# A change to a kernel

A Trainium2 kernel in raw Bass. Each change is traced through the code before it is run; then its result is given, and at the end why.

## The inputs

From the reference program:

~~~python
kernel_name = 'mk_early_fusion_d2_tok_img512_r4_bf597b'
~~~

The reference program's inputs, by name, type and shape:

~~~text
x: float32 [16, 3, 196, 196]
txt: float32 [16, 128, 128]
L0_tok_W: float32 [128, 588]
L0_tok_b: float32 [128]
L0_tok_token: float32 [1, 128]
L0_tok_pos: float32 [197, 128]
L0_attn_Wq: float32 [128, 128]
L0_attn_Wk: float32 [128, 128]
L0_attn_Wv: float32 [128, 128]
L0_attn_W1: float32 [16, 256]
L0_attn_b1: float32 [16]
L0_attn_W2: float32 [1, 16]
L0_attn_b2: float32 [1]
L0_ffn_router_w: float32 [128, 8]
L0_ffn_router_b: float32 [8]
L0_ffn_W1: float32 [8, 128, 512]
L0_ffn_b1: float32 [8, 512]
L0_ffn_W2: float32 [8, 512, 128]
L0_ffn_b2: float32 [8, 128]
L1_attn_mask: bool [512, 512]
L1_attn_padding_mask: bool [4, 512]
L1_attn_wq: float32 [128, 128]
L1_attn_bq: float32 [128]
L1_attn_wk: float32 [128, 128]
L1_attn_bk: float32 [128]
L1_attn_wv: float32 [128, 128]
L1_attn_bv: float32 [128]
L1_attn_wg: float32 [128, 128]
L1_attn_bg: float32 [128]
L1_attn_wo: float32 [128, 128]
L1_attn_bo: float32 [128]
L1_attn_fc1_w: float32 [512, 128]
L1_attn_fc1_b: float32 [512]
L1_attn_fc2_w: float32 [128, 512]
L1_attn_fc2_b: float32 [128]
L1_attn_ln_ffn_g: float32 [512]
L1_attn_ln_ffn_b: float32 [512]
L1_attn_n0_g: float32 [128]
L1_attn_n0_b: float32 [128]
L1_attn_n1_g: float32 [128]
L1_attn_n1_b: float32 [128]
L1_ffn_gate_w: float32 [16, 128]
L1_ffn_expert_bias: float32 [16]
L1_ffn_shared_gate_up: float32 [256, 128]
L1_ffn_shared_down: float32 [128, 128]
L1_ffn_expert_gate_up: float32 [16, 256, 128]
L1_ffn_expert_down: float32 [16, 128, 128]
~~~

## The kernel

This version passes the check below. Parts that the changes do not touch are left out, as marked.

~~~python
import math
from contextlib import ExitStack
import numpy as np
import concourse.bass as bass
from concourse import mybir
FP32 = mybir.dt.float32
U32 = mybir.dt.uint32
ALU = mybir.AluOpType
ACT = mybir.ActivationFunctionType
AX = mybir.AxisListType
B = 16
D = 128
N_PATCH, S_IMG, S_TXT = 14, 197, 128
S = S_IMG + S_TXT
P = 128
NC = (S + P - 1) // P
SP = NC * P
LAST = S - (NC - 1) * P
ROWS = [P] * (NC - 1) + [LAST]
KT, KR = 5, 118
E0, F0 = 8, 512
FC = F0 // P
E1, F1 = 16, 128
NH, HD = 8, 16
AH = 16
QG = P // AH
NG = (S + QG - 1) // QG
FF = 512
EPS = 1e-5
SCALE = 1.0 / math.sqrt(D)
NTH = 12
SLOTS = {(2, 1): (0, 6), (3, 0): (6, 12), (3, 1): (12, 18), (4, 0): (18, 24), (4, 1): (24, 30), (5, 0): (30, 36), (5, 1): (36, NG)}
class Signal:
    def __init__(self, sem, per, start=0):
        self.sem, self.per, self.start = sem, per, start
    def at(self, b, k):
        return b * self.per + k + self.start
def need(eng, sig, b, k, alone=None):
    v = sig.at(b, k)
    if not (isinstance(v, int) and v <= 0):
        eng.wait_ge(sig.sem, v)
        if alone is not None:
            eng.sem_inc(alone.sem, 1)
class Chain:
    def __init__(self, eng, sig, b):
        self.eng, self.sig, self.b, self.n = eng, sig, b, 0
    def __call__(self, ins):
        self.n += 1
        ins.then_inc(self.sig.sem, 1)
        self.eng.wait_ge(self.sig.sem, self.sig.at(self.b, self.n))
    def end(self, per):
        assert self.n == per, (self.n, per)
        return per
def program(nc, t, out, stop=None):
    ctx = ExitStack()
    with ctx:
        def sb(name, shape, dt=FP32):
            return ctx.enter_context(nc.sbuf_tensor(name, shape, dt))
        def signal(name, per=1, start=0):
            return Signal(ctx.enter_context(nc.semaphore(name)), per, start)
        h_all = sb("h_all", [P, B * SP])
        OW = D + NH
        v_all = sb("v_all", [P, B * SP])
        src_d = nc.dram_tensor("src_d", (B, P, SP), FP32, kind="Internal").ap()
        g_d = nc.dram_tensor("g_d", (B, P, SP), FP32, kind="Internal").ap()
        o_d = nc.dram_tensor("o_d", (B, P, NC * OW), FP32, kind="Internal").ap()
# ... lines 67 to 113 left out
        xTm = sb("xTm", [P, SP])
        combm = sb("combm", [P, NC, E1])
        combT = sb("combT", [E0, SP])
        cst = sb("cst", [P, NC, 6]); cmv = sb("cmv", [P, NC, 2]); cve = sb("cve", [P, NC]); crs = sb("crs", [P, NC])
        banks = [ctx.enter_context(nc.psum_tensor(f"bank{i}", [P, 512], FP32)) for i in range(8)]
# ... lines 119 to 124 left out
        def h3(b):
            return h_all[:, bass.ds(b * SP, SP)].rearrange("p (c d) -> p c d", c=NC)
        def h1(b, c):
            return h_all[:, bass.ds(b * SP + c * P, P)]
        def row(x, b):
            return x[bass.ds(b, 1)].rearrange("a p n -> (a p) n")
        def token_stats(x, st, mv, link):
            nc.vector.sem_inc(waited.sem, 1)
            for c in range(NC):
                last = nc.vector.bn_stats(st[:, c, :], x[c])
            link(last)
            nc.vector.sem_inc(waited.sem, 1)
            for c in range(NC):
                last = nc.vector.bn_aggr(mv[:, c, :], st[:, c, :])
            link(last)
        with ExitStack() as l0:
            def sb0(name, shape, dt=FP32):
                return l0.enter_context(nc.sbuf_tensor(name, shape, dt))
# ... lines 143 to 158 left out
            wsum = sb0("wsum", [P, NC]); winv = sb0("winv", [P, NC]); wt = sb0("wt", [P, NC, 2])
            eq = sb0("eq", [P, 2, NC, E0]); cp = sb0("cp", [P, 2, NC, E0])
            sc_ps, h_ps, y_ps, r_ps = banks[2:4], banks[4:6], banks[6], banks[7]
            misc_full, misc_free = signal("misc_full", 14), signal("misc_free", 14)
# ... lines 163 to 166 left out
            nmax_ok, exp_ok = signal("nmax_ok"), signal("exp_ok")
            lg_ok, ex_ok, comb_ok, in_ok = signal("lg_ok"), signal("ex_ok"), signal("comb_ok"), signal("in_ok")
            hid_full, hid_ok = signal("hid_full", E0 * FC), signal("hid_ok", E0 * FC, 2)
            y_full, y_free = signal("y_full", E0, 2), signal("y_free", E0, 1)
            a_chain = signal("a_chain", 17)
            l0_done = signal("l0_done")
# ... lines 173 to 226 left out
            def _(pool):
# ... lines 228 to 233 left out
                nc.gpsimd.affine_select(out=ident[:], in_=ident[:], compare_op=ALU.not_equal, fill=1.0, base=0,
                                        pattern=[[-1, P]], channel_multiplier=1).then_inc(consts.sem, 1)
                def step(att, ret):
                    if ret is not None:
                        need(pool, rvar_ok, ret, 1)
                        nc.gpsimd.tensor_tensor(rs_r[:], ve_r[:], neghalf[:, 0:NC], ALU.pow).then_inc(rrstd_ok.sem, 1)
                    if att is not None:
                        need(pool, var_ok, att, 1)
                        nc.gpsimd.tensor_tensor(rs[:], ve[:], neghalf[:, 0:NC], ALU.pow).then_inc(rstd_ok.sem, 1)
                    if ret is not None:
                        need(pool, src_ok, ret, 1, waited)
                        pool.dma_start(row(src_d, ret), src_st[:]).then_inc(src_saved.sem, 16)
                        need(pool, kvg_ok, ret, 1, waited)
                        pool.dma_start(row(g_d, ret), g_st[:].rearrange("p c d -> p (c d)")).then_inc(g_saved.sem, 16)
                        nc.gpsimd.tensor_copy(v_all[:, bass.ds(ret * SP, SP)].rearrange("p (c d) -> p c d", c=NC), v_st[:, :, 0:D])\
                            .then_inc(v_saved.sem, 1)
                        need(pool, o_ok, ret, 1, waited)
                        pool.dma_start(row(o_d, ret), o_st[:]).then_inc(o_saved.sem, 16)
                    if att is not None:
                        need(pool, var_ok, att, 2)
                        nc.gpsimd.tensor_tensor(rs[:], ve[:], neghalf[:, 0:NC], ALU.pow).then_inc(rstd_ok.sem, 1)
                    if ret is not None:
                        for sig in (src_saved, g_saved, o_saved):
                            need(pool, sig, ret, 16)
                        need(pool, v_saved, ret, 1, parts_free)
# ... lines 259 to 268 left out
            def _(pe):
                def claim(b, n):
                    need(pe, misc_free, b, n - 1)
                    return misc[n % 2]
                def tokens(b):
                    need(pe, patch_in, b, 16)
                    m = claim(b, 0)
                    for c, rows in ((0, P), (1, S_IMG - P)):
                        for k in range(KT):
                            last = nc.tensor.matmul(m[0:rows, c * D:(c + 1) * D], patch[:, k, c * P:c * P + rows], tokw[:, k, :],
                                                    start=(k == 0), stop=(k == KT - 1))
                            if c == 1 and k == KT - 1:
                                last.then_inc(misc_full.sem, 1)
                    pe.drain().then_inc(patch_used.sem, 1)
                def transpose_x(b, n, k):
                    need(pe, xn_ok, b, k)
                    m = claim(b, n)
                    for c in range(NC):
                        last = nc.tensor.transpose(m[:, c * P:(c + 1) * P], xn[:, c * D:(c + 1) * D], ident[:])
                    last.then_inc(misc_full.sem, 1)
                def qkv(b):
                    need(pe, misc_free, b, 2)
                    for n in (2, 3):
                        m = claim(b, n)
                        nc.tensor.matmul(m[:, 0:S], wqkv[:, n - 2, :], xT[:, 0:S], start=True, stop=True).then_inc(misc_full.sem, 1)
                    m = claim(b, 4)
                    for c in range(NC):
                        last = nc.tensor.matmul(m[:, c * D:(c + 1) * D], xT[:, c * P:(c + 1) * P], wqkv[:, 2, :], start=True, stop=True)
                    last.then_inc(misc_full.sem, 1)
                def hidden(b):
                    need(pe, misc_free, b, 4)
                    m = claim(b, 5)
                    nc.tensor.matmul(m[:, 0:S], w1k[:], kT[:], start=True, stop=True)
                    for r in range(QG):
                        last = nc.tensor.matmul(m[:, S:S + NG], w1q[:, r, :], qT[:, r:r + QG * (NG - 1) + 1:QG],
                                                start=(r == 0), stop=(r == QG - 1))
                    last.then_inc(misc_full.sem, 1)
# ... lines 306 to 319 left out
                def probs_T(b):
                    need(pe, exp_ok, b, 1)
                    for kc in range(NC):
                        m = claim(b, 6 + kc)
                        for qc in range(NC):
                            last = nc.tensor.transpose(m[0:ROWS[kc], qc * P:(qc + 1) * P], pr[:, qc, kc * P:kc * P + ROWS[kc]], ident[:])
                        last.then_inc(misc_full.sem, 1)
                def weigh_values(b):
                    need(pe, misc_free, b, 9)
                    m = claim(b, 9)
                    for qc in range(NC):
                        for kc in range(NC):
                            last = nc.tensor.matmul(m[:, qc * D:(qc + 1) * D], pT[0:ROWS[kc], kc, qc * P:(qc + 1) * P],
                                                    v_sb[0:ROWS[kc], kc, :], start=(kc == 0), stop=(kc == NC - 1))
                    last.then_inc(misc_full.sem, 1)
                def router(b):
                    need(pe, misc_free, b, 11)
                    m = claim(b, 11)
                    for c in range(NC):
                        last = nc.tensor.matmul(m[:, c * E0:(c + 1) * E0], xT[:, c * P:(c + 1) * P], rw[:], start=True, stop=True)
                    last.then_inc(misc_full.sem, 1)
                def attend(b, slot):
                    if slot == (0, 0):
                        tokens(b)
                    if slot == (1, 0):
                        transpose_x(b, 1, 1)
                    if slot == (1, 1):
                        qkv(b)
                    if slot == (2, 0):
                        hidden(b)
                    if slot in SLOTS:
                        score_groups(b, *SLOTS[slot])
                    if slot == (6, 0):
                        probs_T(b)
                    if slot == (6, 1):
                        weigh_values(b)
                    if slot == (7, 0):
                        transpose_x(b, 10, 2)
                    if slot == (7, 1):
                        router(b)
                def up(b, e):
                    if e == 0:
                        need(pe, in_ok, b, 1)
                    for f in range(FC):
                        need(pe, hid_ok, b, FC * e + f - 1)
                        nc.tensor.matmul(h_ps[f % 2][:, 0:S], w1[:, e, f * P:(f + 1) * P], xTm[:, 0:S], start=True, stop=True)\
                            .then_inc(hid_full.sem, 1)
                def down(b, e):
                    need(pe, hid_ok, b, FC * (e + 1))
                    need(pe, y_free, b, e)
                    for c in range(NC):
                        for f in range(FC):
                            last = nc.tensor.matmul(y_ps[:, c * D:(c + 1) * D], hid[:, e % 2, f, c * P:(c + 1) * P], w2[:, e, f, :],
                                                    start=(f == 0), stop=(f == FC - 1))
                    last.then_inc(y_full.sem, 1)
                def biases(b):
                    need(pe, comb_ok, b, 1)
                    m = claim(b, 12)
                    for c in range(NC):
                        last = nc.tensor.transpose(m[0:E0, c * P:(c + 1) * P], combm[:, c, 0:E0], ident[:])
                    last.then_inc(misc_full.sem, 1)
                    need(pe, misc_free, b, 13)
                    m = claim(b, 13)
                    for c in range(NC):
                        last = nc.tensor.matmul(m[:, c * D:(c + 1) * D], combT[:, c * P:(c + 1) * P], b2[:], start=True, stop=True)
                    last.then_inc(misc_full.sem, 1)
                def retain(b, slot):
                    if slot == (0, 1):
                        need(pe, src_ok, b, 1)
                        need(pe, r_free, b, 0)
                        for c in range(NC):
                            last = nc.tensor.transpose(r_ps[:, c * P:(c + 1) * P], src_st[:, c * D:(c + 1) * D], ident[:])
                        last.then_inc(r_full.sem, 1)
                    for c in range(NC):
                        if slot == (c + 1, 1):
                            need(pe, r_free, b, c + 1)
                            nc.tensor.matmul(r_ps[:, 0:3 * D], srcT[:, c * P:(c + 1) * P], wkvg[:], start=True, stop=True).then_inc(r_full.sem, 1)
                    if slot == (4, 1):
                        need(pe, r_free, b, 4)
                        nc.tensor.matmul(r_ps[:, 0:S], wq1[:], srcT[:, 0:S], start=True, stop=True)
                        for c in range(NC):
                            last = nc.tensor.matmul(r_ps[:, S:S + D + 1], k_st[0:ROWS[c], c, :], v_st[0:ROWS[c], c, :],
                                                    start=(c == 0), stop=(c == NC - 1))
                        last.then_inc(r_full.sem, 1)
                    if slot == (5, 1):
                        need(pe, r_free, b, 5)
                        for c in range(NC):
                            last = nc.tensor.matmul(r_ps[:, c * OW:(c + 1) * OW], qrT[:, c * P:(c + 1) * P], kv_st[:], start=True, stop=True)
                        last.then_inc(r_full.sem, 1)
                slots = [(e, k) for e in range(E0) for k in range(2)]
                pe.sem_inc(y_full.sem, y_full.start)
                pe.wait_ge(w_tok.sem, 16 * 5)
                pe.wait_ge(consts.sem, 2)
                pe.wait_ge(w_att.sem, 16 * (4 * QG + 4))
                pe.wait_ge(consts_v.sem, 2)
                for slot in slots:
                    attend(0, slot)
                pe.wait_ge(w_moe.sem, 16 * 4)
                pe.wait_ge(w_l1.sem, 16 * 23)
                def step(moe, att, ret):
                    for e in range(E0):
                        if moe is not None:
                            up(moe, e)
                            if e == 0:
                                biases(moe)
                        for k in range(2):
                            if k == 1 and moe is not None:
                                down(moe, e)
                            if att is not None:
                                attend(att, (e, k))
                            if ret is not None:
                                retain(ret, (e, k))
                step(0, 1, None)
                with pe.Fori(0, B - 2) as b:
                    step(b + 1, b + 2, b)
                step(B - 1, None, B - 2)
                step(None, None, B - 1)
                pe.drain().then_inc(l0_done.sem, 1)
            @block.scalar
            def _(act):
                def attend(b, slot):
                    for ahead in {(2, 0): [(2, 1)], (2, 1): [(3, 0)], (3, 0): [(3, 1)], (3, 1): [(4, 0)], (4, 0): [(4, 1)],
                                  (4, 1): [(5, 0)], (5, 0): [(5, 1)]}.get(slot, []):
                        for g in range(*SLOTS[ahead]):
                            if g == 0:
                                need(act, hbias_ok, b, 1)
                            if g >= NTH:
                                need(act, est_ok, b, g - NTH + 1)
                            else:
                                need(act, est_ok, b, 0)
                            nc.scalar.activation(th[:, g % NTH, :], hk[:], ACT.Tanh, bias=hq[:, g:g + 1]).then_inc(tanh_ok.sem, 1)
                    if slot == (6, 0):
                        need(act, nmax_ok, b, 1)
                        need(act, misc_free, b, 0)
                        for c in range(NC):
                            last = nc.scalar.activation(pr[:, c, :], sc[:, c, :], ACT.Exp, bias=nmax[:, c:c + 1], accum_out=rsum[:, c:c + 1])
                        last.then_inc(exp_ok.sem, 1)
                    if slot == (7, 1):
                        need(act, lg_ok, b, 1)
                        nc.scalar.activation(ex[:], lg[:], ACT.Exp).then_inc(ex_ok.sem, 1)
                def gelu(b, e):
                    need(act, y_full, b, e - 1)
                    for f in range(FC):
                        need(act, hid_full, b, FC * e + f + 1)
                        nc.scalar.activation(hid[:, e % 2, f, 0:S], h_ps[f % 2][:, 0:S], ACT.Gelu, bias=b1[:, e * FC + f:e * FC + f + 1])\
                            .then_inc(hid_ok.sem, 1)
                slots = [(e, k) for e in range(E0) for k in range(2)]
                act.sem_inc(hid_ok.sem, hid_ok.start)
                act.wait_ge(consts_v.sem, 2)
                for slot in slots:
                    attend(0, slot)
                act.wait_ge(w_moe.sem, 16 * 4)
                for e in range(E0):
                    gelu(0, e)
                    attend(1, (e, 0))
                    attend(1, (e, 1))
                with act.Fori(1, B - 1) as b:
                    for e in range(E0):
                        gelu(b, e)
                        attend(b + 1, (e, 0))
                        attend(b + 1, (e, 1))
                for e in range(E0):
                    gelu(B - 1, e)
            @block.vector
            def _(dve):
                dve.sem_inc(y_free.sem, y_free.start)
                nc.vector.memset(h_all[64:P, :], 0.0).then_inc(consts_v.sem, 1)
                nc.vector.memset(ones[:], 1.0)
                nc.vector.memset(qT[:, S:SP], 0.0)
                nc.vector.memset(qTs[:, S:SP], 0.0)
                nc.vector.memset(qrT[:, S:SP], 0.0)
                nc.vector.memset(v_st[:], 1.0)
                dve.sem_inc(r_free.sem, r_free.start)
                nc.vector.memset(hid[:], 0.0).then_inc(consts_v.sem, 1)
                dve.wait_ge(w_tok.sem, 16 * 5)
                nc.vector.tensor_tensor(base[:, 0, :], base[:, 0, :], base_add[:, 0, :], ALU.add)
                nc.vector.tensor_tensor(base[0:S_IMG - P, 1, :], base[0:S_IMG - P, 1, :], base_add[0:S_IMG - P, 1, :], ALU.add)\
                    .then_inc(consts_v.sem, 1)
                dve.wait_ge(consts_v.sem, 3)
                dve.wait_ge(txt_in.sem, 32)
                dve.wait_ge(consts.sem, 2)
                dve.wait_ge(w_att.sem, 16 * (4 * QG + 4))
                def evict(b, n):
                    need(dve, misc_full, b, n + 1)
                    return misc[n % 2]
                def normalise(b, k, link):
                    token_stats([h1(b, c) for c in range(NC)], st, mv, link)
                    nc.vector.tensor_scalar(ve[:], mv[:, :, 1], EPS, None, ALU.add).then_inc(var_ok.sem, 1)
                    need(dve, rstd_ok, b, k + 1)
                    for c in range(NC):
                        last = nc.vector.tensor_scalar(xn[:, c * D:(c + 1) * D], h1(b, c), mv[:, c, 0:1], rs[:, c:c + 1],
                                                       ALU.subtract, ALU.mult)
                    last.then_inc(xn_ok.sem, 1)
                def attend(b, slot, link):
                    if slot == (0, 0):
                        m = evict(b, 0)
                        nc.vector.tensor_tensor(h1(b, 0), m[:, 0:D], base[:, 0, :], ALU.add)
                        rows = S_IMG - P
                        last = nc.vector.tensor_tensor(h_all[0:rows, bass.ds(b * SP + P, P)], m[0:rows, D:2 * D], base[0:rows, 1, :], ALU.add)
                        last.then_inc(misc_free.sem, 1)
                        need(dve, misc_free, b, 1)
                        normalise(b, 0, link)
                    if slot == (1, 0):
                        m = evict(b, 1)
                        nc.vector.tensor_copy(xT[:], m[:, 0:SP]).then_inc(misc_free.sem, 1)
                    if slot == (1, 1):
                        m = evict(b, 2)
                        nc.vector.tensor_copy(qT[:, 0:S], m[:, 0:S])
                        nc.vector.tensor_scalar(qTs[:, 0:S], m[:, 0:S], SCALE, None, ALU.mult).then_inc(misc_free.sem, 1)
                        m = evict(b, 3)
                        nc.vector.tensor_copy(kT[:], m[:, 0:S]).then_inc(misc_free.sem, 1)
                        m = evict(b, 4)
                        nc.vector.tensor_copy(v_sb[:].rearrange("p c d -> p (c d)"), m[:, 0:SP]).then_inc(misc_free.sem, 1)
                    if slot == (2, 0):
                        m = evict(b, 5)
                        need(dve, tanh_ok, b, 0)
                        nc.vector.tensor_copy(hk[:], m[:, 0:S])
                        nc.vector.tensor_scalar(hq[:], m[:, S:S + NG], hb1[:], None, ALU.add).then_inc(misc_free.sem, 1)
                        need(dve, misc_free, b, 6)
                        dve.sem_inc(hbias_ok.sem, 1)
                    for c, at in ((0, (3, 1)), (1, (5, 0)), (2, (6, 0))):
                        if slot == at:
                            need(dve, est_ok, b, min(16 * (c + 1), NG))
                            need(dve, exp_ok, b, 0)
                            nc.vector.tensor_scalar(sc[:, c, :], sc_ps[c % 2][:, 0:S], b2a[:], None, ALU.add, ALU.max,
                                                    accum_out=smax[:, c:c + 1]).then_inc(sc_free.sem, 1)
                    if slot == (6, 0):
                        need(dve, sc_free, b, NC)
                        nc.vector.tensor_scalar(nmax[:], smax[:], -1.0, None, ALU.mult).then_inc(nmax_ok.sem, 1)
                        for kc in range(NC):
                            m = evict(b, 6 + kc)
                            nc.vector.tensor_copy(pT[0:ROWS[kc], kc, :], m[0:ROWS[kc], 0:SP]).then_inc(misc_free.sem, 1)
                    if slot == (6, 1):
                        need(dve, exp_ok, b, 1)
                        link(nc.vector.reciprocal(rinv[:], rsum[:]))
                        m = evict(b, 9)
                        for c in range(NC):
                            last = nc.vector.scalar_tensor_tensor(h1(b, c), m[:, c * D:(c + 1) * D], rinv[:, c:c + 1], h1(b, c), ALU.mult, ALU.add)
                        last.then_inc(misc_free.sem, 1)
                        need(dve, misc_free, b, 10)
                        normalise(b, 1, link)
                    if slot == (7, 0):
                        m = evict(b, 10)
                        nc.vector.tensor_copy(xT[:], m[:, 0:SP]).then_inc(misc_free.sem, 1)
                    if slot == (7, 1):
                        need(dve, y_full, b, 0)
                        need(dve, misc_free, b, 11)
                        nc.vector.tensor_copy(xTm[:], xT[:]).then_inc(in_ok.sem, 1)
                        route(b, link)
                def bc(x, n):
                    return x.unsqueeze(2).broadcast_to([P, NC, n])
                def route(b, link):
                    m = evict(b, 11)
                    m3 = m[:, 0:NC * E0].rearrange("p (c e) -> p c e", c=NC)
                    rb3 = rb[:].unsqueeze(1).broadcast_to([P, NC, E0])
                    nc.vector.tensor_tensor(lg[:], m3, rb3, ALU.add).then_inc(misc_free.sem, 1)
                    need(dve, misc_free, b, 12)
                    link(nc.vector.tensor_reduce(lmax[:], lg[:], AX.X, ALU.max))
                    nc.vector.tensor_tensor(lg[:], lg[:], bc(lmax[:], E0), ALU.subtract).then_inc(lg_ok.sem, 1)
                    need(dve, ex_ok, b, 1)
                    link(nc.vector.tensor_reduce(esum[:], ex[:], AX.X, ALU.add))
                    link(nc.vector.reciprocal(einv[:], esum[:]))
                    link(nc.vector.tensor_tensor(prob[:], ex[:], bc(einv[:], E0), ALU.mult))
                    dve.sem_inc(waited.sem, 1)
                    for c in range(NC):
                        last = nc.vector.max(top[:, c, :], prob[:, c, :])
                    link(last)
                    dve.sem_inc(waited.sem, 1)
                    for c in range(NC):
                        last = nc.vector.max_index(tidx[:, c, :], top[:, c, :], prob[:, c, :])
                    link(last)
                    nc.vector.tensor_copy(tidf[:], tidx[:, :, 0:2])
                    link(nc.vector.scalar_tensor_tensor(wsum[:], top[:, :, 0], 1.0, top[:, :, 1], ALU.mult, ALU.add))
                    link(nc.vector.tensor_scalar(wsum[:], wsum[:], 1e-9, None, ALU.add))
                    link(nc.vector.reciprocal(winv[:], wsum[:]))
                    link(nc.vector.tensor_tensor(wt[:], top[:, :, 0:2], bc(winv[:], 2), ALU.mult))
                    io = iota[:, 0:E0].unsqueeze(1).broadcast_to([P, NC, E0])
                    for k in range(2):
                        last = nc.vector.tensor_tensor(eq[:, k], io, bc(tidf[:, :, k], E0), ALU.is_equal)
                    link(last)
                    for k in range(2):
                        last = nc.vector.tensor_tensor(cp[:, k], eq[:, k], bc(wt[:, :, k], E0), ALU.mult)
                    link(last)
                    nc.vector.tensor_tensor(combm[:, :, 0:E0], cp[:, 0], cp[:, 1], ALU.add).then_inc(comb_ok.sem, 1)
                def biases(b):
                    m = evict(b, 12)
                    nc.vector.tensor_copy(combT[:], m[0:E0, 0:SP]).then_inc(misc_free.sem, 1)
                    m = evict(b, 13)
                    nc.vector.tensor_tensor(h_all[:, bass.ds(b * SP, SP)], h_all[:, bass.ds(b * SP, SP)], m[:, 0:SP], ALU.add)\
                        .then_inc(misc_free.sem, 1)
                    need(dve, misc_free, b, 14)
                def add_expert(b, e):
                    if e == 0:
                        need(dve, comb_ok, b, 1)
                    need(dve, y_full, b, e + 1)
                    need(dve, y_free, b, e)
                    for c in range(NC):
                        last = nc.vector.scalar_tensor_tensor(h1(b, c), y_ps[:, c * D:(c + 1) * D], combm[:, c, e:e + 1], h1(b, c),
                                                              ALU.mult, ALU.add)
                    last.then_inc(y_free.sem, 1)
                def retain(b, slot, rlink):
                    if slot == (0, 0):
                        need(dve, y_free, b, E0, waited)
                        token_stats([h1(b, c) for c in range(NC)], st_r, mv_r, rlink)
                        nc.vector.tensor_scalar(ve_r[:], mv_r[:, :, 1], EPS, None, ALU.add).then_inc(rvar_ok.sem, 1)
                    if slot == (0, 1):
                        need(dve, rrstd_ok, b, 1)
                        need(dve, parts_free, b, 0)
                        for c in range(NC):
                            last = nc.vector.tensor_scalar(src_st[:, c * D:(c + 1) * D], h1(b, c), mv_r[:, c, 0:1], rs_r[:, c:c + 1],
                                                           ALU.subtract, ALU.mult)
                        last.then_inc(src_ok.sem, 1)
                    if slot == (1, 0):
                        need(dve, r_full, b, 1)
                        nc.vector.tensor_copy(srcT[:], r_ps[:, 0:SP]).then_inc(r_free.sem, 1)
                    for c in range(NC):
                        if slot == (c + 2, 0):
                            need(dve, r_full, b, c + 2)
                            if c == 0:
                                need(dve, parts_free, b, 0)
                            nc.vector.tensor_tensor(k_st[:, c, :], r_ps[:, 0:D], bkvg[:, 0:D], ALU.add)
                            nc.vector.tensor_tensor(v_st[:, c, 0:D], r_ps[:, D:2 * D], bkvg[:, D:2 * D], ALU.add)
                            nc.vector.tensor_tensor(g_st[:, c, :], r_ps[:, 2 * D:3 * D], bkvg[:, 2 * D:], ALU.add).then_inc(r_free.sem, 1)
                            if c == NC - 1:
                                need(dve, r_free, b, 4)
                                dve.sem_inc(kvg_ok.sem, 1)
                    if slot == (5, 0):
                        need(dve, r_full, b, 5)
                        nc.vector.tensor_scalar(qrT[:, 0:S], r_ps[:, 0:S], bq1[:], None, ALU.add)
                        rlink(nc.vector.tensor_copy(ksum[:], r_ps[:, S + D:S + D + 1]))
                        nc.vector.tensor_tensor(kv_st[:, 0:D], r_ps[:, S:S + D], bd[:], ALU.mult)
                        nc.vector.tensor_scalar(kv_st[:, D:], bd8[:], ksum[:], None, ALU.mult).then_inc(r_free.sem, 1)
                    if slot == (6, 0):
                        need(dve, r_full, b, 6)
                        need(dve, parts_free, b, 0)
                        nc.vector.tensor_copy(o_st[:], r_ps[:, 0:NC * OW]).then_inc(r_free.sem, 1)
                        need(dve, r_free, b, 6)
                        dve.sem_inc(o_ok.sem, 1)
                def step(moe, att, ret):
                    link, rlink = Chain(dve, a_chain, att), Chain(dve, r_chain, ret)
                    for e in range(E0):
                        if e == 0 and moe is not None:
                            biases(moe)
                        for k in range(2):
                            if k == 1 and moe is not None:
                                add_expert(moe, e)
                            if ret is not None:
                                retain(ret, (e, k), rlink)
                            if att is not None:
                                attend(att, (e, k), link)
                    if att is not None:
                        a_chain.per = link.end(a_chain.per)
                    if ret is not None:
                        r_chain.per = rlink.end(r_chain.per)
                step(None, 0, None)
                step(0, 1, None)
                with dve.Fori(0, B - 2) as b:
                    step(b + 1, b + 2, b)
                step(B - 1, None, B - 2)
                step(None, None, B - 1)
                dve.wait_ge(y_free.sem, y_free.at(B, 0))
                dve.wait_ge(w_moe.sem, 16 * 4)
        if stop == "l0":
            fin = signal("fin")
            with nc.Block() as block:
                @block.sync
                def _(sp):
                    for b in range(B):
                        for c in range(NC):
                            sp.dma_start(out[b, c * P:c * P + ROWS[c], :], h_all[0:ROWS[c], b * SP + c * P:b * SP + (c + 1) * P]).then_inc(fin.sem, 16)
                    sp.wait_ge(fin.sem, 16 * B * NC)
            return
        with ExitStack() as l1:
            def sb1(name, shape, dt=FP32):
                return l1.enter_context(nc.sbuf_tensor(name, shape, dt))
            wgu = sb1("wgu", [P, E1 + 1, 2 * F1])
            wdn = sb1("wdn", [P, E1 + 1, D])
            lnb_w = sb1("lnb_w", [P, FC, P])
            o_in = sb1("o_in", [P, NC * OW]); g_in = sb1("g_in", [P, SP]); src_in = sb1("src_in", [P, SP])
            qk_sum = sb1("qk_sum", [P, NC, NH]); qk_abs = sb1("qk_abs", [P, NC, NH]); den = sb1("den", [P, NC, NH]); rden = sb1("rden", [P, NC, NH])
            og = sb1("og", [P, NC, NH, HD]); sq = sb1("sq", [P, NC, NH, HD])
            gsum = sb1("gsum", [P, NC, NH]); gmean = sb1("gmean", [P, NC, NH]); gss = sb1("gss", [P, NC, NH])
            gve = sb1("gve", [P, NC, NH]); grs = sb1("grs", [P, NC, NH])
            sg = sb1("sg", [P, SP]); oT = sb1("oT", [P, SP])
            x_pre = sb1("x_pre", [P, NC, D]); x1 = sb1("x1", [P, NC, D]); x1T = sb1("x1T", [P, S])
            ff = sb1("ff", [P, FC, SP]); ffsq = sb1("ffsq", [P, FC, SP])
            fmean = sb1("fmean", [P, NC]); fms = sb1("fms", [P, NC]); fm2 = sb1("fm2", [P, NC]); fvar = sb1("fvar", [P, NC])
            fve = sb1("fve", [P, NC]); frs = sb1("frs", [P, NC]); fnm = sb1("fnm", [P, NC])
            z = sb1("z", [P, NC, D]); x2 = sb1("x2", [P, NC, D]); x3 = sb1("x3", [P, NC, D])
            aff = sb1("aff", [P, NC, E1]); rscore = sb1("rscore", [P, NC, E1])
            top3 = sb1("top3", [P, NC, 8]); idx3 = sb1("idx3", [P, NC, 8], U32); idf3 = sb1("idf3", [P, NC, 3])
            eq3 = sb1("eq3", [P, 3, NC, E1]); sel = sb1("sel", [P, NC, E1])
            asum = sb1("asum", [P, NC]); ainv = sb1("ainv", [P, NC])
            ast = sb1("ast", [P, NC, 6]); amv = sb1("amv", [P, NC, 2]); ave = sb1("ave", [P, NC]); ars = sb1("ars", [P, NC])
            gate = sb1("gate", [P, 2, S]); hid1 = sb1("hid1", [P, 2, SP])
            head_full, head_free = signal("head_full", NC), signal("head_free", NC)
            w_moe1, o_here, g_here, src_here = signal("w_moe1"), signal("o_here", 16), signal("g_here", 16), signal("src_here", 16)
            o_used, g_used, src_used = signal("o_used"), signal("g_used"), signal("src_used")
            og_ctr, sq_ok, gve_ok, grs_ok, silu_ok, og_ok = (signal(n) for n in ("og_ctr", "sq_ok", "gve_ok", "grs_ok", "silu_ok", "og_ok"))
            oT_full, oT_ok, wo_full, wo_read = (signal(n) for n in ("oT_full", "oT_ok", "wo_full", "wo_read"))
            avar_ok, arstd_ok, xpre_ok, x1g, x1_ok = (signal(n) for n in ("avar_ok", "arstd_ok", "xpre_ok", "x1g", "x1_ok"))
            x1T_full, x1T_ok, fc1_full = signal("x1T_full"), signal("x1T_ok"), signal("fc1_full", FC)
            ff_ok, ffsq_ok = signal("ff_ok", FC), signal("ffsq_ok")
            fc2_full, fc2_read = signal("fc2_full"), signal("fc2_read")
            cvar_ok, crstd_ok = signal("cvar_ok", 3), signal("crstd_ok", 3)
            x2_ok, x3g, x3_ok, xn4_ok = signal("x2_ok"), signal("x3g"), signal("x3_ok"), signal("xn4_ok")
            xT_full, xT_ok, rt_full, rt_read = (signal(n) for n in ("xT_full", "xT_ok", "rt_full", "rt_read"))
            lin_ok, aff_ok = signal("lin_ok"), signal("aff_ok")
            a_link, b_link, h_link = signal("a_link", 10), signal("b_link", 22), signal("h_link", 1)
            gu_full, gate_ok = signal("gu_full", E1 + 1, 0), signal("gate_ok", E1 + 1, 2)
            hid1_ok = signal("hid1_ok", E1 + 1, 2)
            z_full, z_free = signal("z_full", E1 + 1, 2), signal("z_free", E1 + 1, 2)
            out_ok = signal("out_ok", 16)
            gu_ps, z_ps = banks[2:6], banks[6:8]
            NE = E1 + 1
            def back(e):
                return max(e - 1, 0)
            block = l1.enter_context(nc.Block())
            @block.sync
            def _(sp):
                sp.dma_start(wgu[:], t["wgu"]).then_inc(w_moe1.sem, 16)
                sp.dma_start(wdn[:], t["wdn"]).then_inc(w_moe1.sem, 16)
                def load(b):
                    need(sp, o_used, b, 0)
                    sp.dma_start(o_in[:], row(o_d, b)).then_inc(o_here.sem, 16)
                    need(sp, g_used, b, 0)
                    sp.dma_start(g_in[:], row(g_d, b)).then_inc(g_here.sem, 16)
                    need(sp, src_used, b, 0)
                    sp.dma_start(src_in[:], row(src_d, b)).then_inc(src_here.sem, 16)
                def store(b):
                    need(sp, z_free, b, NE)
                    for c in range(NC):
                        dst = out[bass.ds(b, 1), c * P:c * P + ROWS[c], :].rearrange("a s d -> (a s) d")
                        sp.dma_start(dst, h_all[0:ROWS[c], bass.ds(b * SP + c * P, P)]).then_inc(out_ok.sem, 16)
                load(0)
                load(1)
                with sp.Fori(0, B - 2) as b:
                    load(b + 2)
                    store(b)
                store(B - 2)
                store(B - 1)
                sp.wait_ge(out_ok.sem, 16 * NC * B)
            @block.gpsimd
            def _(pool):
                def root(x, y, sig_in, sig_out, b, k):
                    need(pool, sig_in, b, k)
                    nc.gpsimd.tensor_tensor(y[:], x[:], neghalf[:, 0:NC], ALU.pow).then_inc(sig_out.sem, 1)
                def gain(b, x, y, g_, b_, sig_in, sig_mid, sig_out):
                    need(pool, sig_in, b, 1)
                    nc.gpsimd.tensor_tensor(y[:], x[:], g_[:].unsqueeze(1).broadcast_to([P, NC, D]), ALU.mult).then_inc(sig_mid.sem, 1)
                    need(pool, sig_mid, b, 1)
                    nc.gpsimd.tensor_tensor(y[:], y[:], b_[:].unsqueeze(1).broadcast_to([P, NC, D]), ALU.add).then_inc(sig_out.sem, 1)
                def step(two, one):
                    if two is not None:
                        root(cve, crs, cvar_ok, crstd_ok, two, 1)
                        root(cve, crs, cvar_ok, crstd_ok, two, 2)
                    if one is not None:
                        need(pool, gve_ok, one, 1)
                        nc.gpsimd.tensor_tensor(grs[:].rearrange("p c h -> p (c h)"), gve[:].rearrange("p c h -> p (c h)"), neghalf[:], ALU.pow)\
                            .then_inc(grs_ok.sem, 1)
                    if two is not None:
                        gain(two, x2, x3, n1g, n1b, x2_ok, x3g, x3_ok)
                        root(cve, crs, cvar_ok, crstd_ok, two, 3)
                    if one is not None:
                        root(ave, ars, avar_ok, arstd_ok, one, 1)
                        gain(one, x_pre, x1, n0g, n0b, xpre_ok, x1g, x1_ok)
# ... lines 786 to 790 left out
            def _(pe):
# ... lines 792 to 829 left out
                def feed_forward(b, k):
                    if k == 0:
                        need(pe, x1T_ok, b, 1)
                        need(pe, rt_read, b, 0)
                    for f in (2 * k, 2 * k + 1):
                        if k:
                            need(pe, ff_ok, b, f - 1)
                        nc.tensor.matmul(banks[f % 2][:, 0:S], fc1[:, f * P:(f + 1) * P], x1T[:], start=True, stop=True).then_inc(fc1_full.sem, 1)
# ... lines 838 to 860 left out
                def up(b, e):
                    if e == 0:
                        need(pe, lin_ok, b, 1)
                    need(pe, hid1_ok, b, back(e))
                    for k in range(2):
                        last = nc.tensor.matmul(gu_ps[2 * (e % 2) + k][:, 0:S], wgu[:, e, k * F1:(k + 1) * F1], xTm[:, 0:S], start=True, stop=True)
                    last.then_inc(gu_full.sem, 1)
                def down(b, e):
                    need(pe, hid1_ok, b, e + 1)
                    need(pe, z_free, b, back(e))
                    for c in range(NC):
                        last = nc.tensor.matmul(z_ps[e % 2][:, c * D:(c + 1) * D], hid1[:, e % 2, c * P:(c + 1) * P], wdn[:, e, :], start=True, stop=True)
                    last.then_inc(z_full.sem, 1)
                def step(moe, two, one):
                    for e in range(NE):
                        if moe is not None:
                            up(moe, e)
                        if two is not None:
                            second_part(two, e)
                        if one is not None:
                            first_part(one, e)
                            if e == 14:
                                feed_forward(one, 0)
                        if moe is not None and e:
                            down(moe, e - 1)
                        if one is not None and e == 14:
                            feed_forward(one, 1)
                    if moe is not None:
                        down(moe, NE - 1)
                step(None, None, 0)
                step(None, 0, 1)
# ... lines 892 to 897 left out
            def _(act):
# ... lines 899 to 920 left out
                def second_part(b, slot):
                    if slot == 10:
                        need(act, xT_full, b, 1)
                        need(act, lin_ok, b, 0)
                        nc.scalar.activation(xT[:], banks[1][:, 0:SP], ACT.Copy).then_inc(xT_ok.sem, 1)
                    if slot == 12:
                        need(act, rt_full, b, 1)
                        nc.scalar.activation(aff[:], banks[1][:, 0:NC * E1].rearrange("p (c e) -> p c e", c=NC), ACT.Sigmoid).then_inc(aff_ok.sem, 1)
                        need(act, aff_ok, b, 1)
                        act.sem_inc(rt_read.sem, 1)
                def silu(b, e):
                    need(act, gu_full, b, e + 1)
                    need(act, hid1_ok, b, back(e))
                    nc.scalar.activation(gate[:, e % 2, :], gu_ps[2 * (e % 2)][:, 0:S], ACT.Silu).then_inc(gate_ok.sem, 1)
                def step(moe, two, one):
                    for e in range(NE):
                        if moe is not None:
                            silu(moe, e)
                        if two is not None:
                            second_part(two, e)
                        if one is not None:
                            first_part(one, e)
# ... lines 943 to 949 left out
            def _(dve):
# ... lines 951 to 973 left out
                def bc(x, n):
                    return x.unsqueeze(2).broadcast_to([P, NC, n])
                def per_head(x):
                    return x[:].rearrange("p c h -> p (c h)").unsqueeze(2).broadcast_to([P, NC * NH, HD])
                def flat(x):
                    return x[:].rearrange("p c h d -> p (c h) d")
                def normalise(x, y, mean, rstd):
                    for c in range(NC):
                        last = nc.vector.tensor_scalar(y[c], x[c], mean[:, c, 0:1], rstd[:, c:c + 1], ALU.subtract, ALU.mult)
                    return last
# ... lines 984 to 1084 left out
                def hidden(b, e):
                    need(dve, gate_ok, b, e + 1)
                    need(dve, z_full, b, back(e))
                    nc.vector.tensor_tensor(hid1[:, e % 2, 0:S], gate[:, e % 2, :], gu_ps[2 * (e % 2) + 1][:, 0:S], ALU.mult)\
                        .then_inc(hid1_ok.sem, 1)
                def add_expert(b, e):
                    need(dve, z_full, b, e + 1)
                    need(dve, z_free, b, e)
                    if e == 0:
                        hb = h_all[:, bass.ds(b * SP, SP)]
                        nc.vector.tensor_tensor(hb, hb, z_ps[0][:, 0:SP], ALU.add).then_inc(z_free.sem, 1)
                        return
                    for c in range(NC):
                        last = nc.vector.scalar_tensor_tensor(h1(b, c), z_ps[e % 2][:, c * D:(c + 1) * D], combm[:, c, e - 1:e], h1(b, c),
                                                              ALU.mult, ALU.add)
                    last.then_inc(z_free.sem, 1)
                def step(moe, two, one):
                    alink, blink, hlink = Chain(dve, a_link, one), Chain(dve, b_link, two), Chain(dve, h_link, two)
                    for e in range(NE):
                        if moe is not None:
                            hidden(moe, e)
                            if e == NE - 1 and two is not None:
                                need(dve, gu_full, moe, NE)
                        if e == NE - 1 and two is not None:
                            need(dve, xT_ok, two, 1)
                            nc.vector.tensor_copy(xTm[:], xT[:]).then_inc(lin_ok.sem, 1)
                        if moe is not None and e >= 2:
                            add_expert(moe, e - 2)
                        if two is not None:
                            second_part(two, e, blink)
                        if one is not None:
                            first_part(one, e, alink)
                    if moe is not None:
                        add_expert(moe, NE - 2)
                        add_expert(moe, NE - 1)
                    if two is not None:
                        need(dve, z_free, two, 0)
                        hlink(nc.vector.tensor_tensor(combm[:], sel[:], bc(ainv[:], E1), ALU.mult))
                        blink.end(b_link.per)
                    if one is not None:
                        alink.end(a_link.per)
# ... lines 1126 to 1131 left out
def decay_matrices():
    i = np.arange(S)
    diff = (i[:, None] - i[None, :]).astype(np.float64)
    dec = np.log(1.0 - 2.0 ** (-5.0 - np.arange(NH)))
    dm = np.where(diff[None] >= 0, np.exp(np.maximum(diff[None], 0) * dec[:, None, None]), 0.0)
    dm = (dm / np.sqrt(dm.sum(-1, keepdims=True))).astype(np.float32)
    dT = np.zeros((P, NH, NC, S), np.float32)
    sums = np.zeros((P, NC, NH), np.float32)
    for c in range(NC):
        dT[:ROWS[c], :, c, :] = dm[:, :, c * P:c * P + ROWS[c]].transpose(2, 0, 1)
        sums[:ROWS[c], c, :] = dm.sum(-1)[:, c * P:c * P + ROWS[c]].T
    return dT, sums
def kernel(**inputs):
# ... lines 1145 to 1183 left out
    for k, v in a.items():
        v = np.ascontiguousarray(v)
        arrays[f"in_{k}"] = v
        t[k] = nc.dram_tensor(f"in_{k}", v.shape, FP32, kind="ExternalInput").ap()
    out = nc.dram_tensor("out_0", (B, S, D), FP32, kind="ExternalOutput").ap()
# ... lines 1189 to 1191 left out
STOP = None
~~~

## The check

Each version is built for the chip and then run in the instruction-level simulator with its race detector on. The run must end, and the outputs must be finite and agree with the reference within bounds. A version can fail by a data race, a semaphore race, a deadlock, NaN or inf, wrong values, a read of memory that it has not written, or a refusal by the build. The simulator fills memory that was never written with NaN and refuses most reads of bytes that still belong to an earlier tile.

## Change 1, to the kernel above

~~~diff
--- before.py
+++ after.py
@@ -423,12 +423,14 @@
                             if e == 0:
                                 biases(moe)
                         for k in range(2):
-                            if k == 1 and moe is not None:
-                                down(moe, e)
+                            if k == 1 and moe is not None and e:
+                                down(moe, e - 1)
                             if att is not None:
                                 attend(att, (e, k))
                             if ret is not None:
                                 retain(ret, (e, k))
+                    if moe is not None:
+                        down(moe, E0 - 1)
                 step(0, 1, None)
                 with pe.Fori(0, B - 2) as b:
                     step(b + 1, b + 2, b)
@@ -562,7 +564,7 @@
                         m = evict(b, 10)
                         nc.vector.tensor_copy(xT[:], m[:, 0:SP]).then_inc(misc_free.sem, 1)
                     if slot == (7, 1):
-                        need(dve, y_full, b, 0)
+                        need(dve, hid_full, b, 0)
                         need(dve, misc_free, b, 11)
                         nc.vector.tensor_copy(xTm[:], xT[:]).then_inc(in_ok.sem, 1)
                         route(b, link)
@@ -600,7 +602,6 @@
                     for k in range(2):
                         last = nc.vector.tensor_tensor(cp[:, k], eq[:, k], bc(wt[:, :, k], E0), ALU.mult)
                     link(last)
-                    nc.vector.tensor_tensor(combm[:, :, 0:E0], cp[:, 0], cp[:, 1], ALU.add).then_inc(comb_ok.sem, 1)
                 def biases(b):
                     m = evict(b, 12)
                     nc.vector.tensor_copy(combT[:], m[0:E0, 0:SP]).then_inc(misc_free.sem, 1)
@@ -661,12 +662,17 @@
                         if e == 0 and moe is not None:
                             biases(moe)
                         for k in range(2):
-                            if k == 1 and moe is not None:
-                                add_expert(moe, e)
+                            if k == 1 and moe is not None and e:
+                                add_expert(moe, e - 1)
                             if ret is not None:
                                 retain(ret, (e, k), rlink)
                             if att is not None:
                                 attend(att, (e, k), link)
+                    if moe is not None:
+                        add_expert(moe, E0 - 1)
+                    if att is not None:
+                        need(dve, y_free, att, 0)
+                        nc.vector.tensor_tensor(combm[:, :, 0:E0], cp[:, 0], cp[:, 1], ALU.add).then_inc(comb_ok.sem, 1)
                     if att is not None:
                         a_chain.per = link.end(a_chain.per)
                     if ret is not None:
~~~

### Trace

1. Diff, hunk by hunk.
 - PE `step`: at (e, 1) for e >= 1 it issues `down(moe, e - 1)` instead of `down(moe, e)`; `down(moe, E0 - 1)` follows the loop. Touches `hid`, `y_ps` (bank 6), `hid_ok`, `y_free`, `y_full`.
 - DVE `attend` (7, 1): the wait before writing `xTm` moves from `y_full` (b, 0) to `hid_full` (b, 0).
 - DVE `route`: the `combm` write with its `comb_ok` increment leaves the end of the function.
 - DVE `step`: `add_expert(moe, e - 1)` at (e, 1), `add_expert(moe, 7)` after the loop, then `need(dve, y_free, att, 0)` and the `combm` write.

2. Does the `hid` double buffer survive a later `down`? `gelu(b, e)` waits `need(act, y_full, b, e - 1)`, which is 8b + e + 1. With the starting 2 that means 8b + e - 1 downs finished, so down(e - 2), the last reader of `hid[:, e % 2]`, is done. For b=0: e=0 asks 1 and e=1 asks 2, met by `pe.sem_inc(y_full.sem, y_full.start)`; e=2 asks 3, which is down(0). Over the boundary, gelu(1, 1) asks 10, so 8 downs, including down(0, 7) from `hid` half 1. The wait was already loose enough for a lag of one.

3. Can PE stall itself on that wait? `up(b, e)` with f=3 waits `hid_ok` 32b + 4e + 4, hence gelu(e) f=1 finished, which needs down(e - 2). PE order is now up(0), up(1), down(0), up(2), down(1), ..., up(7), down(6), down(7). down(e - 2) is issued at slot (e - 1, 1), before up(e). For e=2 that is down(0) at (1, 1); for e=7, down(5) at (6, 1). No cycle here.

4. `y_ps` bank 6: does a new down overwrite a sum still being read, or meet the reader in the bank? `down(b, e)` waits `y_free` 8b + e + 1; start 1 leaves 8b + e adds, so add(e - 1) has completed. `add_expert(b, e)` waits `y_full` 8b + e + 3, so 8b + e + 1 downs. Both increments ride on the engine instruction itself, and the Trainium skill states that matmuls complete in program order, so the increment on the last matmul covers the group. The pair strictly alternates: for e=0, e=4 and e=7 alike, `need(pe, y_free, b, e)` closes it.

5. Accumulation on `h_all`: add(e) reads what add(e - 1) wrote. The skill warns that DVE order alone does not make a read after write safe; `need(dve, y_free, b, e)` waits on the previous add. The bias add ends with `need(dve, misc_free, b, 14)`. `retain` (0, 0) waits `y_free` 8b + 9, thus all eight adds, the last now issued at the end of the preceding step. Ordered.

6. `xTm`: who reads the old contents, and does `hid_full` cover them? The readers are the `up` matmuls, each `.then_inc(hid_full.sem, 1)`, 32 per batch with start 0. For att=1 the wait is 32, all of up(0, 0..7); for att=15 it is 480. Only PE increments it. For att=0 the value is 0, so no wait is emitted, and no earlier reader exists. Keeping `y_full` at 8b would have required down(7), now issued later, so the exchange is not idle. Can it be met? PE issues up(moe, 7) before its (7, 0) slot; its gelus need down(5) and ACT's exp of (6, 0), both earlier. The new value is published through `in_ok`, which `up` with e=0 awaits.

7. `combm`: is the old matrix still being read when the new one lands? Readers for moe are the PE transpose in `biases`, and the adds. The transpose ended before `evict(b, 12)` passed on DVE in the same step. The adds end at add(moe, 7). With att = moe + 1, `need(dve, y_free, att, 0)` is 8(moe + 1) + 1, exactly all eight adds of moe. For the opening `step(None, 0, None)` it is 1, supplied by `dve.sem_inc(y_free.sem, y_free.start)`. Without the move, add(7) would have read the next batch's weights; the move goes with it.

8. Does `combm` read complete `cp`? `link(last)` after the `cp` loop waits in `route`. `cp` is rewritten only by the next `route`, after `add_expert` with e=0 has waited `comb_ok`, so the late read has finished. The chain count: two `normalise` calls give 4, `rinv` gives 1, `route` gives lmax, esum, einv, prob, top, tidx, two wsum, winv, wt, eq, cp, which is 12. Total 17, equal to `a_chain`; the moved instruction never used `link`.

9. Does the later `comb_ok` create a cycle? PE `biases(moe)` in the next step waits for it after up(moe, 0). DVE gives it after add(previous, 7), which needs down(previous, 7), issued by PE at the end of its previous step. That down needs gelu(7), and add(6) at DVE (7, 1). ACT's `need(act, lg_ok, b, 1)` comes after gelu(7), so route's wait on `ex_ok` does not hold gelu(7). The first `comb_ok` comes in `step(None, 0, None)` with no down involved. No cycle.

10. Middle slots: DVE add(e - 1) at (e, 1) stands before `attend` (e, 1), and PE down(e - 1) stands before its own `attend` (e, 1). At (3, 1): down(2) needs gelu(2) and add(1), both earlier. At (6, 1): down(5) needs gelu(5) and add(4) at DVE (5, 1). `score_groups` is left out; its printed partners (`tanh_ok`, `est_ok`, `sc_free`) keep their slots. ACT's tanh for (4, 0), issued in its slot (3, 1) ahead of gelu(4), asks `est_ok` up to 12, from PE slot (3, 0), ahead of up(4). That closes as well.

11. Last trips: `step(B - 1, None, B - 2)` runs down(15, 7) and add(15, 7) and skips `combm`, as att is None. The final DVE wait `y_free.at(B, 0)` is 129, which is 1 plus 128 adds. PE's `drain` comes after everything. Inside `Fori`, `b + 2` keeps the new waits as expressions of the same form as the others.

12. Weighing: no step leaves a fault. The riskiest new access is the `combm` write at the step's end, against add(moe, 7) reading it; `need(dve, y_free, att, 0)` closes it. Next is the `xTm` overwrite, closed by `hid_full` at 32b. All operands and engines are as before. The forecast is that the version passes.

Verdict before the run: it passes the check (chance of passing: 93 in 100).

### Result

The version passed the check.

## Why change 1 passed

A near version failed with a data race:

~~~text
RaceCondition: Single-core race (core 0)
WRITE(combm) without proper synchronization with prior op READ(combm) which is DVE instruction #160, but this WRITE is only synchronized with DVE instructions through #159.
Prior Instruction I-2534 : DVE TensorScalarPtr wait:S[y_free]>=8 out=[dt.float32@h_all_set:[[6144, 128], [1, 128]]] in=[dt.float32@bank6_set:[[512, 128], [1, 128]], dt.float32@combm_set+7:[[48, 128], [1, 1]], dt.float32@h_all_set:[[6144, 128], [1, 128]]] op0=AluOpType.mult reverse0=False op1=AluOpType.add reverse1=False apply_transpose=False is_tensor_scalar_addr=False is_scalar_tensor_tensor=True is_tensor_tensor_scan=False negate_second_output=False 
[cut]
~~~

From that version to this one:

~~~diff
--- before.py
+++ after.py
@@ -672,4 +672,5 @@
                         add_expert(moe, E0 - 1)
                     if att is not None:
+                        need(dve, y_free, att, 0)
                         nc.vector.tensor_tensor(combm[:, :, 0:E0], cp[:, 0], cp[:, 1], ALU.add).then_inc(comb_ok.sem, 1)
                     if att is not None:
~~~

The easiest place to break is `combm`. The change defers its write to the end of DVE's `step`, directly after `add_expert(moe, E0 - 1)`, whose three `scalar_tensor_tensor` instructions read `combm[:, c, e:e + 1]`.

The line that keeps it right is `need(dve, y_free, att, 0)`. With start 1 and 8 per batch it waits for 8·att + 1, so for att = 1 it waits for 9: the starting 1 plus all eight adds of batch 0. The last of the three instructions of add 7 gives the ninth count.

The near version lacks only that line. Its message names WRITE(combm) against DVE instruction #160, synchronised only through #159. The prior instruction waits `S[y_free]>=8` and reads `combm_set+7`: that is add 7 of batch 0, at c = 0. Its own wait covers the adds up to 6, and nothing covered add 7 itself.

The rule, from the message, is that program order on DVE does not synchronise a write with an earlier read; here a semaphore wait does. Before the change, `comb_ok` was given in `route`, after add 7 had been issued at (7, 1), with `link` waits between. The remaining overwrite, `xTm`, is held by `hid_full` at 32·att, all earlier `up` matmuls.

On a chip. No chip run of this version is shown, and a pass in the simulator leaves that open.

The trace in hindsight. The forecast was right. Step 7 decided it: it counted the `y_free` wait as 8(moe + 1) + 1, the very line the near version lacks. Its reason is the real one.

One figure is false, in step 6: "Keeping `y_full` at 8b". The removed wait is 8b + 2, since `y_full` starts at 2; it does ask for 8b downs, so the point about down(7) holds.

Recounted and sound: 10 for gelu(1, 1), 17 chain links, 480 for att = 15, 12 for `est_ok`, 129 at the end.

The pass settles, for the simulator, that steps 3, 9 and 10 miss no cycle. Step 10 left `score_groups` unseen and leaned on its printed partners.

To carry over. When a DVE write is deferred to just behind DVE reads of the same buffer, check that a semaphore wait covers the last reader's own increment, counted with the signal's start value; queue order alone was refused here by the race detector.
